# Merging the routing and expert phases into one block, with semaphore waits in place of the block boundary, and a new schedule for the low-part weight subtractions

A Trainium2 kernel in raw Bass, reviewed for correctness before it was run.

## The reference

~~~python
import numpy as np
import jax
import jax.numpy as jnp
def _softmax(x, axis=-1):
    return jax.nn.softmax(x, axis=axis)
def _gelu(x):
    return jax.nn.gelu(x, approximate=True)
def _silu(x):
    return jax.nn.silu(x)
def _sigmoid(x):
    return jax.nn.sigmoid(x)
def _layernorm(x, axis=-1, eps=1e-05):
    m = jnp.mean(x, axis=axis, keepdims=True)
    v = jnp.var(x, axis=axis, keepdims=True)
    return (x - m) / jnp.sqrt(v + eps)
def _scatter_add(tgt, idx, src, axis=0):
    return tgt.at[idx].add(src)
def _segment_sum(src, seg, n):
    return jax.ops.segment_sum(src, seg, n)
kernel_name = 'mk_adaln_d1_jaxref_r8_5782fc'
def setup_inputs(seed: int=0):
    np.random.seed(seed)
    _w = jnp.asarray
    def _L0_attn_setup():
        import jax, jax.numpy as jnp
        import numpy as np
        EMBED_DIM = 256
        NUM_HEADS = 16
        HEAD_DIM = EMBED_DIM // NUM_HEADS
        WINDOW = 64
        CHUNK = WINDOW
        SCALE = 1.0 / float(np.sqrt(HEAD_DIM))
        def _sliding_window_attention(q, k, v):
            B, H, S, D = q.shape
            C = CHUNK
            nc = S // C
            qc = q.reshape(B, H, nc, C, D)
            kp = jnp.pad(k, ((0, 0), (0, 0), (C, 0), (0, 0))).reshape(B, H, nc + 1, C, D)
            vp = jnp.pad(v, ((0, 0), (0, 0), (C, 0), (0, 0))).reshape(B, H, nc + 1, C, D)
            kc = jnp.concatenate([kp[:, :, :-1], kp[:, :, 1:]], axis=-2)
            vc = jnp.concatenate([vp[:, :, :-1], vp[:, :, 1:]], axis=-2)
            qa = jnp.arange(C)
            ka = jnp.arange(2 * C)
            diff = C + qa[:, None] - ka[None, :]
            base = (diff >= 0) & (diff <= WINDOW)
            kv_pos = (jnp.arange(nc)[:, None] - 1) * C + ka[None, :]
            mask = base[None, :, :] & (kv_pos >= 0)[:, None, :]
            scores = jnp.einsum('bhncd,bhnkd->bhnck', qc, kc) * SCALE
            scores = jnp.where(mask[None, None], scores, -jnp.inf)
            attn = jax.nn.softmax(scores, axis=-1)
            out = jnp.einsum('bhnck,bhnkd->bhncd', attn, vc)
            return out.reshape(B, H, S, D)
        key = jax.random.key(seed)
        k1, k2, k3 = jax.random.split(key, 3)
        B, S, E = (2, 512, EMBED_DIM)
        x = jax.random.normal(k1, (B, S, E), dtype=jnp.float32)
        w_qkv = jax.random.normal(k2, (3 * E, E), dtype=jnp.float32) * (1.0 / np.sqrt(E))
        w_out = jax.random.normal(k3, (E, E), dtype=jnp.float32) * (1.0 / np.sqrt(E))
        return {'x': x, 'w_qkv': w_qkv, 'w_out': w_out}
    _L0_attn_in = _L0_attn_setup()
    def _L0_ffn_setup():
        import jax, jax.numpy as jnp
        import numpy as np
        from jax import lax
        H = 256
        I = 176
        E = 16
        K = 4
        ISH = 2 * I
        B, S = (4, 256)
        def _router(xf, rg_w, ru_w, extra_scale, extra_bias):
            g = xf @ rg_w.T
            u = xf @ ru_w.T
            scores = jnp.abs(u * jax.nn.silu(g))
            probs = jax.nn.softmax(scores.astype(jnp.float32), axis=-1)
            biased = probs + extra_bias[None, :]
            _, idx = lax.top_k(biased, K)
            orig = 1.0 + probs * extra_scale[None, :]
            w = jnp.take_along_axis(orig, idx, axis=1).astype(xf.dtype)
            return (w, idx)
        key = jax.random.key(seed)
        ks = jax.random.split(key, 12)
        sc = 0.02
        return {'x': jax.random.normal(ks[0], (B, S, H), dtype=jnp.float32), 'rg_w': jax.random.normal(ks[1], (E, H), dtype=jnp.float32) * sc, 'ru_w': jax.random.normal(ks[2], (E, H), dtype=jnp.float32) * sc, 'extra_scale': jnp.zeros((E,), dtype=jnp.float32), 'extra_bias': jnp.zeros((E,), dtype=jnp.float32), 'Wg': jax.random.normal(ks[3], (E, I, H), dtype=jnp.float32) * sc, 'Wu': jax.random.normal(ks[4], (E, I, H), dtype=jnp.float32) * sc, 'Wd': jax.random.normal(ks[5], (E, H, I), dtype=jnp.float32) * sc, 'Sg': jax.random.normal(ks[6], (ISH, H), dtype=jnp.float32) * sc, 'Su': jax.random.normal(ks[7], (ISH, H), dtype=jnp.float32) * sc, 'Sd': jax.random.normal(ks[8], (H, ISH), dtype=jnp.float32) * sc}
    _L0_ffn_in = _L0_ffn_setup()
    _L0_c = _w((lambda *s: np.random.randn(*s).astype(np.float32) * 0.05)(1, 256))
    _L0_wmod = _w((lambda *s: np.random.randn(*s).astype(np.float32) * 0.05)(256, 6 * 256) * 256 ** (-0.5))
    _d = {'L0_attn_x': _L0_attn_in['x'], 'L0_attn_w_qkv': _L0_attn_in['w_qkv'], 'L0_attn_w_out': _L0_attn_in['w_out'], 'L0_ffn_rg_w': _L0_ffn_in['rg_w'], 'L0_ffn_ru_w': _L0_ffn_in['ru_w'], 'L0_ffn_extra_scale': _L0_ffn_in['extra_scale'], 'L0_ffn_extra_bias': _L0_ffn_in['extra_bias'], 'L0_ffn_Wg': _L0_ffn_in['Wg'], 'L0_ffn_Wu': _L0_ffn_in['Wu'], 'L0_ffn_Wd': _L0_ffn_in['Wd'], 'L0_ffn_Sg': _L0_ffn_in['Sg'], 'L0_ffn_Su': _L0_ffn_in['Su'], 'L0_ffn_Sd': _L0_ffn_in['Sd'], 'L0_c': _L0_c, 'L0_wmod': _L0_wmod}
    _x0 = _d['L0_attn_x']
    _d['L0_attn_x'] = jax.random.normal(jax.random.fold_in(jax.random.key(seed), 1), (1, 2048, 256), dtype=_x0.dtype)
    del _x0
    return _d
def reference(L0_attn_x, L0_attn_w_qkv, L0_attn_w_out, L0_ffn_rg_w, L0_ffn_ru_w, L0_ffn_extra_scale, L0_ffn_extra_bias, L0_ffn_Wg, L0_ffn_Wu, L0_ffn_Wd, L0_ffn_Sg, L0_ffn_Su, L0_ffn_Sd, L0_c, L0_wmod):
    def _L0_attn_ref(x, w_qkv, w_out):
        import jax, jax.numpy as jnp
        import numpy as np
        EMBED_DIM = 256
        NUM_HEADS = 16
        HEAD_DIM = EMBED_DIM // NUM_HEADS
        WINDOW = 64
        CHUNK = WINDOW
        SCALE = 1.0 / float(np.sqrt(HEAD_DIM))
        def _sliding_window_attention(q, k, v):
            B, H, S, D = q.shape
            C = CHUNK
            nc = S // C
            qc = q.reshape(B, H, nc, C, D)
            kp = jnp.pad(k, ((0, 0), (0, 0), (C, 0), (0, 0))).reshape(B, H, nc + 1, C, D)
            vp = jnp.pad(v, ((0, 0), (0, 0), (C, 0), (0, 0))).reshape(B, H, nc + 1, C, D)
            kc = jnp.concatenate([kp[:, :, :-1], kp[:, :, 1:]], axis=-2)
            vc = jnp.concatenate([vp[:, :, :-1], vp[:, :, 1:]], axis=-2)
            qa = jnp.arange(C)
            ka = jnp.arange(2 * C)
            diff = C + qa[:, None] - ka[None, :]
            base = (diff >= 0) & (diff <= WINDOW)
            kv_pos = (jnp.arange(nc)[:, None] - 1) * C + ka[None, :]
            mask = base[None, :, :] & (kv_pos >= 0)[:, None, :]
            scores = jnp.einsum('bhncd,bhnkd->bhnck', qc, kc) * SCALE
            scores = jnp.where(mask[None, None], scores, -jnp.inf)
            attn = jax.nn.softmax(scores, axis=-1)
            out = jnp.einsum('bhnck,bhnkd->bhncd', attn, vc)
            return out.reshape(B, H, S, D)
        B, S, E = x.shape
        H, D = (NUM_HEADS, HEAD_DIM)
        qkv = x @ w_qkv.T
        qkv = qkv.reshape(B, S, 3, H, D).transpose(2, 0, 3, 1, 4)
        q, k, v = (qkv[0], qkv[1], qkv[2])
        o = _sliding_window_attention(q, k, v)
        o = o.transpose(0, 2, 1, 3).reshape(B, S, E)
        return o @ w_out.T
    def _L0_ffn_ref(x, rg_w, ru_w, extra_scale, extra_bias, Wg, Wu, Wd, Sg, Su, Sd):
        import jax, jax.numpy as jnp
        import numpy as np
        from jax import lax
        H = 256
        I = 176
        E = 16
        K = 4
        ISH = 2 * I
        B, S = (4, 256)
        def _router(xf, rg_w, ru_w, extra_scale, extra_bias):
            g = xf @ rg_w.T
            u = xf @ ru_w.T
            scores = jnp.abs(u * jax.nn.silu(g))
            probs = jax.nn.softmax(scores.astype(jnp.float32), axis=-1)
            biased = probs + extra_bias[None, :]
            _, idx = lax.top_k(biased, K)
            orig = 1.0 + probs * extra_scale[None, :]
            w = jnp.take_along_axis(orig, idx, axis=1).astype(xf.dtype)
            return (w, idx)
        shape = x.shape
        xf = x.reshape(-1, H)
        w, idx = _router(xf, rg_w, ru_w, extra_scale, extra_bias)
        coeff = jnp.einsum('tk,tke->te', w, jax.nn.one_hot(idx, E, dtype=w.dtype))
        def step(y, ew):
            wg, wu, wd, c = ew
            h = jax.nn.silu(xf @ wg.T) * (xf @ wu.T)
            return (y + h @ wd.T * c[:, None], None)
        y0 = jnp.zeros_like(xf)
        y, _ = lax.scan(step, y0, (Wg, Wu, Wd, coeff.T))
        z = jax.nn.silu(xf @ Sg.T) * (xf @ Su.T) @ Sd.T
        return (y + z).reshape(shape)
    x = L0_attn_x
    mod = (_silu(L0_c) @ L0_wmod).reshape(L0_c.shape[0], 6, 1, -1)
    sa, ca, ga, sb, cb, gb = (mod[:, 0], mod[:, 1], mod[:, 2], mod[:, 3], mod[:, 4], mod[:, 5])
    ga = (2 * (ga >= 0) - 1) * jnp.maximum(jnp.abs(ga), 0.25)
    gb = (2 * (gb >= 0) - 1) * jnp.maximum(jnp.abs(gb), 0.25)
    h = _layernorm(x, axis=-1) * (1 + ca) + sa
    x = x + ga * _L0_attn_ref(h, L0_attn_w_qkv, L0_attn_w_out)
    h = _layernorm(x, axis=-1) * (1 + cb) + sb
    x = x + gb * _L0_ffn_ref(h, L0_ffn_rg_w, L0_ffn_ru_w, L0_ffn_extra_scale, L0_ffn_extra_bias, L0_ffn_Wg, L0_ffn_Wu, L0_ffn_Wd, L0_ffn_Sg, L0_ffn_Su, L0_ffn_Sd)
    return x
_drawn_inputs = setup_inputs
def setup_inputs(seed=0):
    import zlib
    import numpy as np
    out = dict(_drawn_inputs(seed))
    spreads = {'L0_ffn_extra_scale': (0.0, 0.8), 'L0_ffn_extra_bias': (0.0, 0.8)}
    factors = {'L0_ffn_rg_w': 8.0,
     'L0_ffn_ru_w': 8.0,
     'L0_ffn_Wg': 8.0,
     'L0_ffn_Wu': 8.0,
     'L0_ffn_Wd': 8.0,
     'L0_ffn_Sg': 8.0,
     'L0_ffn_Su': 8.0,
     'L0_ffn_Sd': 8.0}
    for name, (base, spread) in spreads.items():
        noise = np.random.default_rng([zlib.crc32(name.encode()), seed]).standard_normal(out[name].shape)
        drawn = base * np.exp(spread * noise) if base else spread * noise
        out[name] = jnp.asarray(drawn.astype(out[name].dtype))
    for name, factor in factors.items():
        out[name] = (out[name] * factor).astype(out[name].dtype)
    return out
~~~

## The kernel before

This version passed the check below.

Parts that the change does not touch are left out, as marked.

~~~python
from contextlib import ExitStack
import concourse.bass as bass
from concourse import mybir
P = 128
S_LEN, D = 2048, 256
HEADS, DH = 16, 16
CH = 64
KD = D // P
TILES = S_LEN // P
GROUPS = TILES // 2
NE, TOPK, FI = 16, 4, 176
FH = FI // 2
SH_I = 2 * FI
SH_K = -(-SH_I // P)
EPS = 1e-5
SCALE = 1.0 / DH ** 0.5
BIG = 2.0 ** 100
HALF = 2 * DH
VALID = 3 * HALF
MASKS = 2 * (CH - 1)
WIN = 3 * CH
CAP = S_LEN + P
STEPS = (S_LEN * TOPK + NE * (P - 1)) // P
ONE_V = 2 * DH
VC = ONE_V + 1
WIDE = 3
UNROLL, HEAD, TAIL = 24, 18, 13
STEPS_RUN = HEAD + TAIL + -(-(STEPS - HEAD - TAIL) // UNROLL) * UNROLL
FIRST = NE // 2
W_GU, W_DN = KD * 2 * FI, 2 * D
TB_PAD, TB_COL = 2, 20
L1_OPS, L2_OPS = 16, 16
R_OPS, P_OPS, RP_OPS = 20, 4, 9
W_EXP = W_GU + W_DN
HW = D + 2 * NE
IDS = D + NE
HI_IN_TAIL, HI_AHEAD, LO_AHEAD = 11, 13, 5
LOW_STEPS = (0, 1, 3, 4, 5, 7, 8, 9, 11, 12, 13)
PLACES = TOPK * S_LEN
LD = 3 * 16
F32 = mybir.dt.float32
F32R = mybir.dt.float32r
U32 = mybir.dt.uint32
I32 = mybir.dt.int32
ALU = mybir.AluOpType
ACT = mybir.ActivationFunctionType
AX = mybir.AxisListType
def plain(eng):
    eng.nop(nofuse=True)
def each_tile(body):
    for n in range(TILES):
        body(n, n % 4, n // 2, n // 4)
def for_steps(eng, body, count):
    for s in range(HEAD):
        body(s, s, s // 4, s == 0, s == HEAD - 1)
    with eng.Fori(0, (count - HEAD - TAIL) // UNROLL) as j:
        for u in range(UNROLL):
            body(UNROLL * j + HEAD + u, (HEAD + u) % UNROLL, UNROLL // 4 * j + (HEAD + u) // 4, u == 0, u == UNROLL - 1)
    for s in range(count - TAIL, count):
        body(s, s % UNROLL, s // 4, s == count - TAIL, s == count - 1)
def runs(n, low, high=None):
    return not isinstance(n, int) or (n >= low and (high is None or n <= high))
class Chain:
# ... lines 64 to 101 left out
def split_hi(eng, T, e):
    eng.activation(T["gu_hi"][:, e, :], T["raw"][:, e, 0:W_GU], ACT.Copy).then_inc(T["w_hi2"], 1)
    eng.activation(T["dn_hi"][0:FH, e, :], T["raw"][0:FH, e, W_GU:W_EXP], ACT.Copy).then_inc(T["w_hi2"], 1)
def fill_up(nc, eng, A, T, low, high):
    for e in range(low, high):
        row = eng.value_load(T["pad_i"][0:1, e:e + 1])
        row = nc.s_assert_within(row, 0, NE * CAP, skip_runtime_bounds_check_because="a count of at most 2048 rows")
        eng.dma_start(T["xs_scr"][bass.ds(row, P), :], A["pads"][e * P:(e + 1) * P, :]).then_inc(T["pad_st"], 16)
def load_raw(eng, A, T, low, high, loaded):
    at = slice(low, high)
    eng.dma_start(T["raw"][:, at, 0:W_GU], A["egu"][:, at].rearrange("p e k x -> p e (k x)")).then_inc(loaded, 16)
    eng.dma_start(T["raw"][0:FH, at, W_GU:W_EXP], A["ed"][:, at].rearrange("p e k x -> p e (k x)")).then_inc(loaded, 16)
def project_qkv(nc, A, T, ctx, own):
    def sb(name, shape, dt=F32):
        return ctx.enter_context(nc.sbuf_tensor(name, shape, dt))
    def pb(name, shape):
        return ctx.enter_context(nc.psum_tensor(name, shape, F32))
    def sem(name):
        return own.enter_context(nc.semaphore(name))
# ... lines 121 to 158 left out
    TH = [pb(f"TH{i}", [P, 512]) for i in range(2)]
    QB = [pb(f"QB{i}", [P, 512]) for i in range(4)]
    VB = [pb(f"VB{i}", [P, 512]) for i in range(2)]
# ... lines 162 to 172 left out
    T.update(valid_set=valid_set, k_ld=k_ld, e_ld=e_ld, z_st=z_st, cst=cst, mod_cp=mod_cp, wo_lo=wo_lo, qk_lo=qk_lo, qk_st=qk_st,
             q0_ld=q0_ld, k0_ld=k0_ld, k1_ld=k1_ld, v_mm=v_mm, v_ev=v_ev)
    block = T["block"]
    x_t = A["x"].rearrange("(c n q) d -> n c q d", c=2, n=TILES)
    def for_groups(eng, body):
        for g in range(GROUPS):
            body(g, g % 2, g // 2)
    @block.sync
    def _(eng):
        eng.dma_start(c_in[:, :], A["c"]).then_inc(c_ld, 16)
# ... lines 183 to 221 left out
        for_groups(eng, group)
    @block.scalar
    def _(eng):
        for j, w in enumerate(("wq", "wk", "wv", "wo")):
# ... lines 226 to 256 left out
        def group(g, u, i):
# ... lines 258 to 266 left out
            if g == GROUPS - 1:
# ... lines 268 to 270 left out
                for c in range(2):
                    eng.activation(T["Q2"][0][:, :, c, :], T["QC"][:, :, 0, :], ACT.Copy,
                                   scale=T["half"][0:VALID + 1, c:c + 1]).then_inc(T["q_spread"], 1)
            for j in range(2):
                eng.wait_ge(v_mm, 2 * g + j + 1)
# ... lines 276 to 281 left out
        for_groups(eng, group)
    @block.gpsimd
    def _(eng):
        for i in range(2):
# ... lines 286 to 318 left out
        for_groups(eng, group)
    @block.vector
    def _(eng):
        def f(ap):
# ... lines 323 to 405 left out
        for_groups(eng, group)
    @block.tensor
    def _(eng):
        def modulation(b, bank):
# ... lines 410 to 462 left out
def attention_and_routing(nc, A, T, ctx, own):
    def sb(name, shape, dt=F32):
        return ctx.enter_context(nc.sbuf_tensor(name, shape, dt))
    def pb(name, shape):
        return ctx.enter_context(nc.psum_tensor(name, shape, F32))
    def sem(name):
        return own.enter_context(nc.semaphore(name))
# ... lines 470 to 498 left out
    onehot = sb("onehot", [P, 2, 2, TOPK, NE])
    ohs = sb("ohs", [P, 2, TOPK, NE])
    rank_f = sb("rank_f", [P, 2, NE])
    mask_e = sb("mask_e", [P, 2, 2, NE], F32R)
    msum = sb("msum", [P, 2, 2, NE], F32R)
    tab = sb("tab", [P, 8, NE])
    tab2 = sb("tab2", [P, 2, NE, NE])
    col = sb("col", [P, 8])
    entry_c = sb("entry_c", [P, 2])
    h2, slot_u, disp = T["h2"], T["slot_u"], T["disp"]
    count, steps_c, pad_i, step_i = T["count"], T["steps_c"], T["pad_i"], T["step_i"]
    X, Y = pb("X", [P, 512]), pb("Y", [P, 512])
    SB = [pb(f"SB{i}", [P, 512]) for i in range(2)]
    TB = [pb(f"TB{i}", [P, 512]) for i in range(2)]
    O = pb("O", [P, 2, 512])
    first, xres_ld = sem("first"), sems("xres_ld", 4)
    q_ld, keys_ld, q_spread, kv_zero = sem("q_ld"), sems("keys_ld", 2), T["q_spread"], sem("kv_zero")
    s_mm, s_red, mt_mm, mt_cp = sem("s_mm"), sem("s_red"), sem("mt_mm"), sem("mt_cp")
    mm_ld = sems("mm_ld", 2)
    st_mm, exp_done, pv_mm, nrm = sem("st_mm"), sem("exp_done"), sem("pv_mm"), sem("nrm")
    to_mm, oT_hi, oT_lo, out_mm, res_done = sem("to_mm"), sem("oT_hi"), sem("oT_lo"), sem("out_mm"), sem("res_done")
    ln2_dve, ln2_act, ln2_mod, h2_ready = [sem(x) for x in ("ln2_dve", "ln2_act", "ln2_mod", "h2_ready")]
    th2_mm, h2T_hi, h2T_lo = sem("th2_mm"), sem("h2T_hi"), sem("h2T_lo")
    x1_st, h2_st = sems("x1_st", 4), sems("h2_st", 2)
    r_mm, r_act, r_dve, r_pool, rank_mm, p_dve = [sem(x) for x in ("r_mm", "r_act", "r_dve", "r_pool", "rank_mm", "p_dve")]
    cnt_mm, cnt_cp, tb, col_mm, step_tab = [sem(x) for x in ("cnt_mm", "cnt_cp", "tb", "col_mm", "step_tab")]
    block = T["block"]
    x_t = A["x"].rearrange("(c n q) d -> n c q d", c=2, n=TILES)
    LAST, PAIRS = TILES - 1, TILES // 2
    def slots(p):
        return slice(4, 6) if p == PAIRS - 1 else slice(2 * (p % 2), 2 * (p % 2) + 2)
    def modulate(eng, p, sent):
        eng.wait_ge(ln2_act, 2 * p + 2)
        if runs(p, 1):
            eng.wait_ge(h2_ready, p)
        eng.tensor_tensor(h2t[:, :, :], xn2[:, :, :], mod[:, 3:4, :].broadcast_to([P, 2, D]), ALU.mult).then_inc(ln2_mod, 1)
        eng.wait_ge(ln2_mod, p + 1)
        if sent is not None:
            eng.wait_ge(h2_st[p % 2], 32 * sent + 32)
            for j in range(2):
                eng.wait_ge(disp[2 * (p % 2) + j], 16 * TOPK * sent + 16)
        eng.tensor_tensor(h2[:, slots(p), 0:D], h2t[:, :, :], mod[:, 2:3, :].broadcast_to([P, 2, D]), ALU.add).then_inc(h2_ready, 1)
    def weights(eng, g, n):
        par = g % 2
        c = Chain(eng, r_pool, RP_OPS * g + RP_OPS)
        k_of = [onehot[:, par, :, k, :] for k in range(TOPK)]
        eng.wait_ge(r_pool, RP_OPS * g + RP_OPS)
        eng.wait_ge(r_dve, R_OPS * g + R_OPS)
        c.mark(eng.tensor_tensor(rw[:, 0], rt[:, 7, :, :], esc[:, 0:1, :].broadcast_to([P, 2, NE]), ALU.mult)).wait(True)
        c.mark(eng.tensor_scalar(rw[:, 1], rw[:, 0], 1.0, None, ALU.add)).wait()
        c.mark(eng.tensor_tensor(h2[:, slots(g), D:IDS], mask_e[:, par].bitcast(F32), rw[:, 1], ALU.mult))
# ... lines 550 to 555 left out
        assert c.k == RP_OPS
    @block.sync
    def _(eng):
        for t in range(4):
# ... lines 560 to 588 left out
        def queries_in(g):
            eng.wait_ge(q_spread, 4 * g)
            if not isinstance(g, int):
                plain(eng)
# ... lines 593 to 600 left out
        def tile(n, t, e, i):
# ... lines 602 to 617 left out
            if isinstance(n, int) and n < 4:
                for x in range(FIRST // 4 * n, FIRST // 4 * (n + 1)):
                    eng.dma_start(T["raw"][:, x, 0:W_GU], A["egu"][:, x].rearrange("p k x -> p (k x)")).then_inc(T["w_first"], 16)
                    eng.dma_start(T["raw"][0:FH, x, W_GU:W_EXP], A["ed"][:, x].rearrange("p k x -> p (k x)")).then_inc(T["w_first"], 16)
        each_tile(tile)
        keep_x1(LAST, 3)
        keep_h2(PAIRS - 1, 1)
        eng.wait_ge(tb, TB_PAD)
        fill_up(nc, eng, A, T, 0, 11)
        for t in range(4):
            eng.wait_ge(x1_st[t], 32 * (TILES // 4) + 32)
            if t < 2:
                eng.wait_ge(h2_st[t], 32 * (PAIRS // 2) + 32)
                eng.wait_ge(disp[t], 16 * TOPK * (TILES // 4) + 16)
    @block.scalar
    def _(eng):
        def max_out(n, e, p2):
# ... lines 635 to 659 left out
        def spread(n, t, c, count):
            if count is not None:
                eng.wait_ge(q_ld, LD * count)
            if runs(n, 4):
                eng.wait_ge(st_mm, 4 * n - 12)
            eng.activation(Q2[t][:, :, c, :], QC[:, :, t % 2, :], ACT.Copy, scale=half[0:VALID + 1, c:c + 1]).then_inc(q_spread, 1)
        def exps(n, q):
            eng.wait_ge(st_mm, 4 * n + q + 1)
# ... lines 668 to 702 left out
        eng.wait_ge(pv_mm, 4 * TILES)
        load_raw(eng, A, T, FIRST, FIRST + 4, T["w_rest"])
        load_raw(eng, A, T, FIRST + 4, NE - 1, T["w_rest"])
        router_exp(PAIRS - 2, 0)
        normalise_x1(PAIRS - 1, 1)
        router_exp(PAIRS - 2, 1)
        eng.wait_ge(T["w_first"], 32 * FIRST)
        split_hi(eng, T, 0)
        h2_hi(PAIRS - 1)
# ... lines 712 to 716 left out
        for e in range(4, FIRST):
            split_hi(eng, T, e)
        eng.wait_ge(tb, TB_PAD)
        fill_up(nc, eng, A, T, 11, NE)
        eng.wait_ge(T["w_rest"], 64)
        for e in range(FIRST, HI_IN_TAIL):
            split_hi(eng, T, e)
    @block.gpsimd
    def _(eng):
        eng.nop(nofuse=True).then_inc(r_pool, RP_OPS)
# ... lines 727 to 759 left out
        for g in (PAIRS - 2, PAIRS - 1):
            for j in range(2):
                dispatch(g, j)
    @block.vector
    def _(eng):
        def f(ap):
# ... lines 766 to 874 left out
        def steps_table():
            c = Chain(eng, tb, 0)
            n_t, cum, before, shift, pads = [tab[:, i, :] for i in range(5)]
            part, nothing, j128 = steps_c[:, 0:1], steps_c[:, 1:2], steps_c[:, 2:2 + NE]
            e_row, e_cap = iota_e[:, 0, :], iota_e[:, 1, :]
            def over(ap, outer):
                return (ap.unsqueeze(2) if outer else ap.unsqueeze(1)).broadcast_to([P, NE, NE])
            eng.wait_ge(cnt_cp, 1)
            eng.wait_ge(T["z_st"], 32)
            c.mark(eng.tensor_tensor(pads, e_cap, count[:, :], ALU.add)).wait()
# ... lines 885 to 904 left out
            assert c.k == TB_COL
            eng.wait_ge(col_mm, 1)
            eng.tensor_copy(step_i[:, :, :], TB[1][0:1, 0:2 * P].rearrange("p (a x) -> p a x", a=2)).then_inc(step_tab, 1)
        eng.memset(msum[:, 0, 0, :].bitcast(F32), 0.0).then_inc(first, 1)
        for q in range(4):
# ... lines 910 to 961 left out
        place(PAIRS - 1)
        eng.wait_ge(cnt_mm, 1)
        eng.tensor_copy(count[:, :], TB[0][:, 0:NE]).then_inc(cnt_cp, 1)
        steps_table()
    @block.tensor
    def _(eng):
        def keys(par, head, j):
# ... lines 969 to 1031 left out
        eng.nop(nofuse=True).then_inc(rank_mm, 1)
        eng.wait_ge(q_spread, 2)
        eng.wait_ge(T["cst"], 9)
        eng.wait_ge(T["k0_ld"], 2 * LD)
# ... lines 1036 to 1038 left out
        transpose_max(0, 0)
        eng.wait_ge(q_spread, 4)
        scores(1, 1, 0)
        scores(1, 1, 1)
        def tile(n, t, e, i):
# ... lines 1044 to 1084 left out
            if runs(n, 0, TILES - 3):
                eng.wait_ge(q_spread, 2 * n + 6)
                if n == 0:
                    eng.wait_ge(T["k1_ld"], 2 * LD)
# ... lines 1089 to 1107 left out
        ranks(PAIRS - 1, 1, SB[1])
        eng.matmul(TB[0][:, 0:NE], tri[:, 1, :], msum[:, 0, 0, :], start=True, stop=True).then_inc(cnt_mm, 1)
        eng.wait_ge(tb, TB_COL)
        for a in range(2):
            mm = eng.matmul(TB[1][0:1, a * P:(a + 1) * P], entry_c[:, a:a + 1], ident[:, :], start=True, stop=True)
        mm.then_inc(col_mm, 1)
def experts_and_output(nc, A, T, out, ctx, own):
    def sb(name, shape, dt=F32):
        return ctx.enter_context(nc.sbuf_tensor(name, shape, dt))
    def pb(name, shape):
        return ctx.enter_context(nc.psum_tensor(name, shape, F32))
    def sem(name):
        return own.enter_context(nc.semaphore(name))
# ... lines 1121 to 1124 left out
    NS = STEPS_RUN
    to_add, planes, gu_hi, dn_hi, w_hi2 = [T[x] for x in ("to_add", "planes", "gu_hi", "dn_hi", "w_hi2")]
    with ExitStack() as early:
        sgu_raw = early.enter_context(nc.sbuf_tensor("sgu_raw", [P, KD, 2, SH_I], F32))
        sdn_raw = early.enter_context(nc.sbuf_tensor("sdn_raw", [P, SH_K, D], F32))
# ... lines 1130 to 1132 left out
    sdn_hi = sb("sdn_hi", [P, SH_K, D], F32R)
    x_st = sb("x_st", [P, 4, HW])
    coef = sb("coef", [P, UNROLL])
    ids_st = sb("ids_st", [P, UNROLL], I32)
    xT = sb("xT", [P, 2, 2, KD, P], F32R)
    g_act = sb("g_act", [P, 2, SH_I])
    h_act = sb("h_act", [P, 2, SH_K * P])
    aT = sb("aT", [P, 2, 2, SH_K, P], F32R)
    y_st = sb("y_st", [P, 2, D])
    XT = [pb(f"XT{i}", [P, 512]) for i in range(2)]
    GU = [pb(f"GU{i}", [P, 512]) for i in range(2)]
    HT = [pb(f"HT{i}", [P, 512]) for i in range(2)]
    YP = [pb(f"YP{i}", [P, 512]) for i in range(2)]
    sgu_ld, sdn_ld, w_last = sem("sgu_ld"), sem("sdn_ld"), sem("w_last")
    w_rest, pad_st = T["w_rest"], T["pad_st"]
    sh_hi, sh_lo, sdn_gb, h_zero = sem("sh_hi"), sem("sh_lo"), sem("sdn_gb"), sem("h_zero")
    gu_lo, dn_lo = sem("gu_lo"), sem("dn_lo")
    xs_ld = sems("xs_ld", 4)
    xt_mm, xT_hi2, xT_lo2 = sem("xt_mm"), sem("xT_hi2"), sem("xT_lo2")
    gu_mm, silu, gated = sem("gu_mm"), sem("silu"), sem("gated")
    ht_mm, aT_hi, aT_lo = sem("ht_mm"), sem("aT_hi"), sem("aT_lo")
    y_mm, y_out, picked = sem("y_mm"), sem("y_out"), sem("picked")
    sent = T["sent"]
    four_ld, add_ld, fold, z_fold = sems("four_ld", TILES // 2), sems("add_ld", 4), sem("fold"), sem("z_fold")
    z_late, final, o_out = sem("z_late"), sem("final"), sem("o_out")
    block = ctx.enter_context(nc.Block())
    def results(s8):
        return y_st[:, s8, :] if s8 < 2 else h2[:, s8 - 2, 0:D]
    def step_entry(eng, a, s, most):
        value = eng.value_load(step_i[0:1, a, bass.ds(s, 1)])
        return nc.s_assert_within(value, 0, most, skip_runtime_bounds_check_because="the table's entries are bounded where it is made")
    def gu_of(tensor, e, k):
        return tensor[:, bass.ds(e, 1), k * 2 * FI:(k + 1) * 2 * FI].rearrange("p o x -> p (o x)")
    def dn_of(tensor, e, k):
        at = W_GU if tensor is lo else 0
        return tensor[0:FH, bass.ds(e, 1), at + k * D:at + (k + 1) * D].rearrange("p o x -> p (o x)")
    def tile_of(scr, n):
        return scr.rearrange("(p n) d -> n p d", n=TILES)[n]
    KEPT = 2
    LOADED = (1, 0, 2, 3, 4, 5, 6, 7)
    def load_add(eng, q):
        at = slice(4 * q, 4 * q + 4)
        eng.dma_start(to_add[:, at, :], T["x1_scr"].rearrange("(p n) d -> p n d", p=P)[:, at, :]).then_inc(add_ld[q], 16)
    def load_planes(eng, g):
        at = slice(2 * g, 2 * g + 2)
        eng.dma_start(planes[:, at], ys[0:PLACES, :].rearrange("(p n k) d -> p n k d", p=P, k=TOPK)[:, at]).then_inc(four_ld[g], 16)
    @block.sync
    def _(eng):
        def load_h2(n):
            eng.wait_ge(xt_mm, NS + n - 3)
            if n < 4:
                eng.wait_ge(picked, NS + n - 3)
            t = (NS + n) % 4
            eng.dma_start(x_st[:, t, 0:D], tile_of(T["h2_scr"], n)).then_inc(xs_ld[t], 16)
        def load_x(s, t):
            if runs(s, 4):
                eng.wait_ge(xt_mm, s - 3)
                plain(eng)
                eng.wait_ge(picked, s - 3)
                plain(eng)
            row = step_entry(eng, 0, s, NE * CAP + 3 * P)
            eng.dma_start(x_st[:, t, :], xs[bass.ds(row, P), :]).then_inc(xs_ld[t], 16)
        eng.wait_ge(pad_st, 16 * NE)
        for t in range(4):
            eng.wait_ge(T["disp"][t], 16 * TOPK * (TILES // 4) + 16)
        for s in range(4):
            load_x(s, s)
        def step(s, r, i, first, last):
            if runs(s, 0, NS - 5):
                load_x(s + 4, r % 4)
            else:
                load_h2(s - (NS - 4))
        for_steps(eng, step, NS)
        def store_out(g):
            at = slice(2 * g, 2 * g + 2)
            eng.dma_start(out.rearrange("(p n) d -> p n d", p=P)[:, at, :], to_add[:, at, :]).then_inc(o_out, 16)
        eng.wait_ge(gu_mm, NS)
        load_add(eng, 0)
        for n in range(4, TILES):
            load_h2(n)
        for k, g in enumerate(LOADED):
            eng.wait_ge(final, k + 1)
            store_out(g)
        eng.wait_ge(o_out, 16 * (TILES // 2))
    @block.scalar
    def _(eng):
        def x_hi(w, p2):
            eng.wait_ge(xt_mm, w + 1)
            if runs(w, 2):
                eng.wait_ge(gu_mm, w - 1)
            eng.activation(xT[:, p2, 0, :, :], XT[p2][:, 0:D].rearrange("p (k x) -> p k x", k=KD), ACT.Copy).then_inc(xT_hi2, 1)
        def gate(w, p2, bank, width):
            eng.wait_ge(gu_mm, w + 1)
            if runs(w, 2):
                eng.wait_ge(gated, w - 1)
            eng.activation(g_act[:, p2, 0:width], bank[:, 0:width], ACT.Silu).then_inc(silu, 1)
        def a_hi(w, p2, rows, k):
            eng.wait_ge(ht_mm, w + 1)
            if runs(w, 2):
                eng.wait_ge(y_mm, w - 1)
            eng.activation(aT[0:rows, p2, 0, 0:k, :], HT[p2][0:rows, 0:k * P].rearrange("p (k x) -> p k x", k=k),
                           ACT.Copy).then_inc(aT_hi, 1)
        for e in range(HI_IN_TAIL, HI_AHEAD):
            split_hi(eng, T, e)
        x_hi(0, 0)
        x_hi(1, 1)
        def pick(s, r):
            entry = step_entry(eng, 1, s, NE - 1)
            eng.activation(coef[:, r:r + 1], x_st[:, r % 4, bass.ds(D + entry, 1)], ACT.Copy)
            eng.activation(ids_st[:, r:r + 1], x_st[:, r % 4, bass.ds(IDS + entry, 1)].bitcast(I32), ACT.Copy).then_inc(picked, 1)
        for s in range(2):
            pick(s, s)
        def step(s, r, i, first, last):
            p2 = r % 2
            gate(s, p2, GU[p2], FI)
            x_hi(s + 2, p2)
            if runs(s, 1):
                a_hi(s - 1, 1 - p2, FH, 2)
            if runs(s, 0, NS - 3):
                pick(s + 2, (r + 2) % UNROLL)
            if isinstance(s, int) and HI_AHEAD + s < NE:
                if HI_AHEAD + s == NE - 1:
                    eng.wait_ge(w_last, 32)
                split_hi(eng, T, HI_AHEAD + s)
            if isinstance(s, int) and NS - 4 <= s < NS - 2:
                k = s - (NS - 4)
                eng.wait_ge(sgu_ld, 16)
                eng.activation(sgu_hi[:, k, :, :], sgu_raw[:, k, :, :], ACT.Copy).then_inc(sh_hi, 1)
            if isinstance(s, int) and s == NS - 2:
                eng.wait_ge(sdn_gb, 1)
                eng.activation(sdn_hi[:, :, :], sdn_raw[:, :, :], ACT.Copy).then_inc(sh_hi, 1)
        for_steps(eng, step, NS)
        for n in range(TILES):
            p2 = (NS + n) % 2
            gate(NS + n, p2, GU[0], SH_I)
            if n < TILES - 2:
                x_hi(NS + n + 2, p2)
            if n == 0:
                a_hi(NS - 1, 1 - p2, FH, 2)
            else:
                a_hi(NS + n - 1, 1 - p2, P, SH_K)
        a_hi(NS + TILES - 1, (NS + TILES - 1) % 2, P, SH_K)
    @block.gpsimd
    def _(eng):
        def dn_low(e):
            eng.wait_ge(w_hi2, 2 * e + 2)
            eng.tensor_tensor(lo[0:FH, e, W_GU:W_EXP], raw[0:FH, e, W_GU:W_EXP],
                              dn_hi[0:FH, e, :].bitcast(F32), ALU.subtract).then_inc(dn_lo, 1)
        for e in range(3):
            dn_low(e)
        load_raw(eng, A, T, NE - 1, NE, w_last)
        eng.dma_start(sgu_raw[:, :, :, :], A["sgu"]).then_inc(sgu_ld, 16)
        eng.dma_start(sdn_raw[:, :, :], A["sd"]).then_inc(sdn_ld, 16)
        for e in range(3, FIRST):
            dn_low(e)
        for p in range(2):
            eng.wait_ge(sent[p], 32)
        def step(s, r, i, first, last):
            q = r // 2 % 2
            if r % 2 == 0 and runs(s, 4):
                eng.wait_ge(sent[q], 32 * i + 32)
                plain(eng)
            eng.wait_ge(y_out, s + 1)
            plain(eng)
            eng.indirect_dma_start(ys, bass.IndirectOffsetOnAxis(ap=ids_st[:, r:r + 1].bitcast(U32), axis=0), results(r % 8),
                                   None).then_inc(sent[q], 16)
            if isinstance(s, int) and FIRST + s < NE:
                dn_low(FIRST + s)
        for_steps(eng, step, NS)
        eng.wait_ge(y_mm, NS)
        for p in range(2):
            eng.wait_ge(sent[p], 32 + 16 * len([s for s in range(NS) if s // 2 % 2 == p]))
        for n, g in enumerate(LOADED):
            load_planes(eng, g)
            if 1 <= n <= 3:
                load_add(eng, n)
        k = 0
        for n in range(KEPT, TILES):
# ... lines 1311 to 1314 left out
            for a, b in ((planes[:, n, 0:2, :], planes[:, n, 2:4, :]), (planes[:, n, 0, :], planes[:, n, 1, :]),
# ... lines 1316 to 1319 left out
                k += 1
    @block.vector
    def _(eng):
        def x_lo(w, p2):
# ... lines 1324 to 1339 left out
                eng.wait_ge(sent[r // 2 % 2], 32 * i)
            eng.scalar_tensor_tensor(out=results(r % 8), in0=YP[r % 2][:, 0:D], scalar=coef[:, r:r + 1], in1=gb[:, :],
                                     op0=ALU.mult, op1=ALU.mult).then_inc(y_out, 1)
        def keep_late(n):
            eng.wait_ge(y_mm, NS + n + 1)
            eng.wait_ge(add_ld[n // 4], 16)
            eng.tensor_tensor(to_add[:, n, :], YP[(NS + n) % 2][:, 0:D], to_add[:, n, :], ALU.add).then_inc(z_late, 1)
        def add_late(n):
            eng.wait_ge(y_mm, NS + n + 1)
            eng.wait_ge(fold, 3 * (n - KEPT) + 3)
            done = eng.tensor_tensor(to_add[:, n, :], YP[(NS + n) % 2][:, 0:D], planes[:, n, 0, :], ALU.add)
            done.then_inc(final if n % 2 else z_late, 1)
        def add_kept(k, g):
            at = slice(2 * g, 2 * g + 2)
            eng.wait_ge(four_ld[g], 16)
            eng.tensor_tensor(planes[:, at, 0:2, :], planes[:, at, 0:2, :], planes[:, at, 2:4, :], ALU.add).then_inc(z_fold, 1)
            eng.wait_ge(z_fold, 2 * k + 1)
            eng.tensor_tensor(planes[:, at, 0, :], planes[:, at, 0, :], planes[:, at, 1, :], ALU.add).then_inc(z_fold, 1)
            eng.wait_ge(z_fold, 2 * k + 2)
            eng.wait_ge(z_late, KEPT)
            eng.tensor_tensor(to_add[:, at, :], to_add[:, at, :], planes[:, at, 0, :], ALU.add).then_inc(final, 1)
        def gu_low(e):
            eng.wait_ge(w_hi2, 2 * e + 1)
            eng.tensor_tensor(lo[:, e, 0:W_GU], raw[:, e, 0:W_GU], gu_hi[:, e, :].bitcast(F32), ALU.subtract).then_inc(gu_lo, 1)
        eng.memset(h_act[:, :, SH_I:SH_K * P], 0.0).then_inc(h_zero, 1)
        for e in range(3):
            gu_low(e)
        x_lo(0, 0)
        x_lo(1, 1)
        for e in range(3, LO_AHEAD):
            gu_low(e)
        def step(s, r, i, first, last):
            p2 = r % 2
            gating(s, p2, GU[p2][:, FI:2 * FI], FI)
            x_lo(s + 2, p2)
            if runs(s, 2):
                y_gate(s - 2, (r - 2) % UNROLL, i if r % 4 >= 2 else i - 1)
            if runs(s, 1):
                a_lo(s - 1, 1 - p2, FH, 2)
            if isinstance(s, int) and s in LOW_STEPS:
                gu_low(LO_AHEAD + LOW_STEPS.index(s))
            if isinstance(s, int) and s == NS - 4:
                eng.wait_ge(sdn_ld, 16)
                eng.tensor_tensor(sdn_raw[:, :, :], sdn_raw[:, :, :],
                                  gb[:, :].unsqueeze(1).broadcast_to([P, SH_K, D]), ALU.mult).then_inc(sdn_gb, 1)
            if isinstance(s, int) and NS - 3 <= s < NS - 1:
                k = s - (NS - 3)
                eng.wait_ge(sh_hi, k + 1)
                eng.tensor_tensor(sgu_lo[:, k, :, :], sgu_raw[:, k, :, :], sgu_hi[:, k, :, :].bitcast(F32),
                                  ALU.subtract).then_inc(sh_lo, 1)
            if isinstance(s, int) and s == NS - 1:
                eng.wait_ge(sh_hi, 3)
                eng.tensor_tensor(sdn_lo[:, :, :], sdn_raw[:, :, :], sdn_hi[:, :, :].bitcast(F32), ALU.subtract).then_inc(sh_lo, 1)
        for_steps(eng, step, NS)
        for n in range(TILES):
            p2 = (NS + n) % 2
# ... lines 1396 to 1413 left out
        add_late(TILES - 1)
    @block.tensor
    def _(eng):
        def transpose_x(w, t, count):
# ... lines 1418 to 1428 left out
        def shared_gate_up(w, p2):
            eng.wait_ge(xT_lo2, w + 1)
            eng.wait_ge(gated, w)
            if w == NS:
                eng.wait_ge(sh_lo, KD)
            for u in range(2):
                mm = three(eng, GU[u][:, 0:SH_I], [x_pairs(p2, k) + (sgu_hi[:, k, u, :], sgu_lo[:, k, u, :]) for k in range(KD)])
            mm.then_inc(gu_mm, 1)
        def shared_down(w, p2):
            eng.wait_ge(aT_lo, w + 1)
            if w == NS:
                eng.wait_ge(sh_lo, KD + 1)
            three(eng, YP[p2][:, 0:D], [(aT[:, p2, 0, k, :], aT[:, p2, 1, k, :], sdn_hi[:, k, :], sdn_lo[:, k, :])
                                        for k in range(SH_K)]).then_inc(y_mm, 1)
        def gate_up(w, p2, e):
            eng.wait_ge(xT_lo2, w + 1)
            three(eng, GU[p2][:, 0:2 * FI],
                  [x_pairs(p2, k) + (gu_of(gu_hi, e, k), gu_of(lo, e, k)) for k in range(KD)]).then_inc(gu_mm, 1)
        def down(w, p2, e):
            eng.wait_ge(aT_lo, w + 1)
            three(eng, YP[p2][:, 0:D],
                  [(aT[0:FH, p2, 0, k, :], aT[0:FH, p2, 1, k, :], dn_of(dn_hi, e, k), dn_of(lo, e, k))
                   for k in range(2)]).then_inc(y_mm, 1)
        def load_entry(s):
            return step_entry(eng, 1, s, NE - 1)
        transpose_x(0, 0, 1)
        transpose_x(1, 1, 1)
        entry = {}
        def step(s, r, i, first, last):
            w, p2, t = s, r % 2, r % 4
            if isinstance(s, int) and s < NE:
                eng.wait_ge(gu_lo, s + 1)
            if first:
                entry.clear()
                entry[0] = load_entry(s)
            k = len(entry) - 1
            gate_up(w, p2, entry[k])
            before = entry[k - 2] if k >= 2 else load_entry(s - 2) if runs(s, 2) else None
            if not last:
                entry[k + 1] = load_entry(s + 1)
            transpose_x(w + 2, (t + 2) % 4, i + (2 if t >= 2 else 1))
            if isinstance(s, int) and 2 <= s < NE + 2:
                eng.wait_ge(dn_lo, s - 1)
            if runs(s, 2):
                down(w - 2, p2, before)
            if runs(s, 1):
                transpose_a(w - 1, 1 - p2, FH, 2)
        for_steps(eng, step, NS)
        for n in range(TILES):
            w, p2 = NS + n, (NS + n) % 2
            shared_gate_up(w, p2)
            if n < TILES - 2:
                transpose_x(w + 2, (w + 2) % 4, (w + 2) // 4 + 1)
            if n < 2:
                down(w - 2, p2, load_entry(w - 2))
            else:
                shared_down(w - 2, p2)
            if n == 0:
                transpose_a(w - 1, 1 - p2, FH, 2)
            else:
                transpose_a(w - 1, 1 - p2, P, SH_K)
        transpose_a(NS + TILES - 1, p2, P, SH_K)
        for w in (NS + TILES - 2, NS + TILES - 1):
            shared_down(w, w % 2)
def program(nc, A, out):
    with ExitStack() as keep:
        T = {}
        for name, shape in (("q_scr", (GROUPS, 2, 2, 2, P, P)), ("k_scr", (GROUPS, 2, 2, 2, P, WIN)),
                            ("x1_scr", (S_LEN, D)), ("h2_scr", (S_LEN, D)), ("xs_scr", (NE * CAP + 4 * P, HW)),
                            ("ys_scr", (PLACES + (NE + 4) * P, D))):
            T[name] = nc.dram_tensor(name, shape, F32).ap()
        for name, shape, dt in (("ident", [P, P], F32), ("iota_e", [P, 2, NE], F32), ("gb", [P, D], F32), ("count", [P, NE], F32),
                                ("h2", [P, 6, HW], F32), ("ids", [P, TILES], F32),
                                ("steps_c", [P, 2 + NE], F32), ("pad_i", [P, NE], I32), ("step_i", [1, 2, P], I32),
                                ("slot_u", [P, 2, 2, TOPK], U32)):
            T[name] = keep.enter_context(nc.sbuf_tensor(name, shape, dt))
        T["disp"] = [keep.enter_context(nc.semaphore(f"disp{t}")) for t in range(4)]
        for name in ("w_first", "w_rest", "pad_st", "w_hi2", "q_spread"):
            T[name] = keep.enter_context(nc.semaphore(name))
        T["sent"] = [keep.enter_context(nc.semaphore(f"sent{p}")) for p in range(2)]
        with ExitStack() as last_use:
            T["to_add"] = last_use.enter_context(nc.sbuf_tensor("to_add", [P, TILES, D], F32))
        for name, shape in (("gu_hi", [P, NE, W_GU]), ("dn_hi", [P, NE, W_DN])):
            T[name] = keep.enter_context(nc.sbuf_tensor(name, shape, F32R))
        gu_place, dn_place = [T[x][:, :, :].rearrange("p e x -> p (e x)") for x in ("gu_hi", "dn_hi")]
        rows, q_size, k_size = VALID + 1, HEADS * 2 * CH, HEADS * WIN
        T["Q2"] = [gu_place[0:rows, i * q_size:(i + 1) * q_size].rearrange("p (h c x) -> p h c x", h=HEADS, c=2) for i in (3, 0, 1, 2)]
        T["w_hl"] = gu_place[:, 0:KD * 6 * D].rearrange("p (k l x) -> p k l x", k=KD, l=2)
        at = KD * 6 * D
        T["hT"] = gu_place[:, at:at + 8 * KD * WIN].rearrange("p (b k l c x) -> p b k l c x", b=2, k=KD, l=2, c=2)
        at = 4 * q_size
        T["MM"] = [gu_place[0:MASKS + 1, at:at + HEADS * P]]
        at = at + HEADS * P
        T["wo_hl"] = gu_place[:, at:at + KD * 2 * D].rearrange("p (k l x) -> p k l x", k=KD, l=2)
        T["K2"] = [dn_place[0:rows, i * k_size:(i + 1) * k_size].rearrange("p (h x) -> p h x", h=HEADS) for i in range(2)]
        T["QC"] = dn_place[0:rows, 2 * k_size:2 * k_size + q_size].rearrange("p (h j x) -> p h j x", h=HEADS, j=2)
        place = keep.enter_context(ExitStack())
        raw = place.enter_context(nc.sbuf_tensor("raw", [P, NE, W_EXP], F32))
        flat = raw[:, :, :].rearrange("p e x -> p (e x)")
        at_v, at_x1 = FIRST * W_EXP, FIRST * W_EXP + (TILES * HEADS + WIDE - 1) * VC
        T["raw"], T["lent"] = raw, flat[:, 0:at_v]
        T["VW"] = flat[:, at_v:at_x1].rearrange("p (h x) -> p h x", x=VC)
        T["x1"] = flat[:, at_x1:at_x1 + 4 * D].rearrange("p (t d) -> p t d", t=4)
        with ExitStack() as shared:
            for name, shape, dt in (("mod", [P, 4, D], F32), ("esc", [P, 2, NE], F32),
                                    ("mask_key", [MASKS + 1, P], F32R), ("mask_qry", [MASKS, P], F32R),
                                    ("tri", [P, 2, P], F32R), ("r_hl", [P, KD, 2, 2 * NE], F32R),
                                    ("half", [P, 2], F32)):
                T[name] = shared.enter_context(nc.sbuf_tensor(name, shape, dt))
            T["MM"].append(shared.enter_context(nc.sbuf_tensor("MM_1", [MASKS + 1, HEADS * P], F32R)))
            T["block"] = shared.enter_context(nc.Block())
            with ExitStack() as ctx:
                project_qkv(nc, A, T, ctx, keep)
            with ExitStack() as ctx:
                attention_and_routing(nc, A, T, ctx, keep)
        place.close()
        with ExitStack() as last_use:
            T["planes"] = last_use.enter_context(nc.sbuf_tensor("planes", [P, TILES, TOPK, D], F32))
        T["lo"] = keep.enter_context(nc.sbuf_tensor("lo", [P, NE, W_EXP], F32R))
        with ExitStack() as ctx:
            experts_and_output(nc, A, T, out, ctx, keep)
def constants():
    import numpy as np
    q, r = np.arange(CH), np.arange(CH - 1)
    masks = np.zeros((MASKS + 1, 2, P), np.float32)
    masks[r, 0, r] = 1
    masks[CH - 1 + r, 0, CH + 1 + r] = 1
    masks[MASKS, 0, :] = 1
    hidden = np.concatenate([q[None, :] > r[:, None], q[None, :] <= r[:, None]], 0)
    masks[:MASKS, 1, :] = np.where(np.concatenate([hidden, hidden], 1), -BIG, 0.0)
    tris = np.zeros((P, 2, P), np.float32)
    tris[:, 0, :] = np.triu(np.ones((P, P)), 1)
    tris[:, 1, :] = 1
    halves = (np.arange(P)[:, None] // DH % 2 == np.arange(2)[None, :]).astype(np.float32)
    e = np.arange(NE, dtype=np.float32)
    iotas = np.broadcast_to(np.stack([e, e * CAP]), (P, 2, NE))
    w = np.arange(P)[:, None]
    steps = np.concatenate([w, NE * CAP + P * (w % 4), np.tile(P * e, (P, 1))], 1)
# ... lines 1567 to 1593 left out
def kernel(**inputs):
# ... lines 1595 to 1599 left out
    A = {name[3:]: nc.dram_tensor(name, a.shape, mybir.dt.from_np(a.dtype), kind="ExternalInput").ap()
         for name, a in arrays.items()}
    out = nc.dram_tensor("out_x", (S_LEN, D), F32, kind="ExternalOutput").ap()
# ... lines 1603 to 1606 left out
~~~

## The change

The change opens one `nc.Block()` around the whole program, so the engines no longer meet at a barrier between routing and the expert steps. Each engine can start expert preparation (weight splitting, low parts, shared-weight loads) as soon as its own routing work ends. `step_tab` and `cnt_cp` become program-wide semaphores that guard the step table and the memory reused by the late loads. Ten `gu_low` subtractions now run ahead of the step loop, and the other six are spread over steps 0 to 10.

~~~diff
--- before.py
+++ after.py
@@ -33,10 +33,10 @@
 R_OPS, P_OPS, RP_OPS = 20, 4, 9
 W_EXP = W_GU + W_DN
 HW = D + 2 * NE
 IDS = D + NE
-HI_IN_TAIL, HI_AHEAD, LO_AHEAD = 11, 13, 5
-LOW_STEPS = (0, 1, 3, 4, 5, 7, 8, 9, 11, 12, 13)
+HI_IN_TAIL, HI_AHEAD, LO_AHEAD = 11, 13, 10
+LOW_STEPS = (0, 2, 4, 6, 8, 10)
 PLACES = TOPK * S_LEN
 LD = 3 * 16
 F32 = mybir.dt.float32
 F32R = mybir.dt.float32r
@@ -520,9 +520,10 @@
     ln2_dve, ln2_act, ln2_mod, h2_ready = [sem(x) for x in ("ln2_dve", "ln2_act", "ln2_mod", "h2_ready")]
     th2_mm, h2T_hi, h2T_lo = sem("th2_mm"), sem("h2T_hi"), sem("h2T_lo")
     x1_st, h2_st = sems("x1_st", 4), sems("h2_st", 2)
     r_mm, r_act, r_dve, r_pool, rank_mm, p_dve = [sem(x) for x in ("r_mm", "r_act", "r_dve", "r_pool", "rank_mm", "p_dve")]
-    cnt_mm, cnt_cp, tb, col_mm, step_tab = [sem(x) for x in ("cnt_mm", "cnt_cp", "tb", "col_mm", "step_tab")]
+    cnt_mm, tb, col_mm = [sem(x) for x in ("cnt_mm", "tb", "col_mm")]
+    cnt_cp, step_tab = T["cnt_cp"], T["step_tab"]
     block = T["block"]
     x_t = A["x"].rearrange("(c n q) d -> n c q d", c=2, n=TILES)
     LAST, PAIRS = TILES - 1, TILES // 2
     def slots(p):
@@ -1154,9 +1155,9 @@
     y_mm, y_out, picked = sem("y_mm"), sem("y_out"), sem("picked")
     sent = T["sent"]
     four_ld, add_ld, fold, z_fold = sems("four_ld", TILES // 2), sems("add_ld", 4), sem("fold"), sem("z_fold")
     z_late, final, o_out = sem("z_late"), sem("final"), sem("o_out")
-    block = ctx.enter_context(nc.Block())
+    block = T["block"]
     def results(s8):
         return y_st[:, s8, :] if s8 < 2 else h2[:, s8 - 2, 0:D]
     def step_entry(eng, a, s, most):
         value = eng.value_load(step_i[0:1, a, bass.ds(s, 1)])
@@ -1191,8 +1192,9 @@
                 eng.wait_ge(picked, s - 3)
                 plain(eng)
             row = step_entry(eng, 0, s, NE * CAP + 3 * P)
             eng.dma_start(x_st[:, t, :], xs[bass.ds(row, P), :]).then_inc(xs_ld[t], 16)
+        eng.wait_ge(T["step_tab"], 1)
         eng.wait_ge(pad_st, 16 * NE)
         for t in range(4):
             eng.wait_ge(T["disp"][t], 16 * TOPK * (TILES // 4) + 16)
         for s in range(4):
@@ -1239,8 +1241,9 @@
         def pick(s, r):
             entry = step_entry(eng, 1, s, NE - 1)
             eng.activation(coef[:, r:r + 1], x_st[:, r % 4, bass.ds(D + entry, 1)], ACT.Copy)
             eng.activation(ids_st[:, r:r + 1], x_st[:, r % 4, bass.ds(IDS + entry, 1)].bitcast(I32), ACT.Copy).then_inc(picked, 1)
+        eng.wait_ge(T["step_tab"], 1)
         for s in range(2):
             pick(s, s)
         def step(s, r, i, first, last):
             p2 = r % 2
@@ -1279,8 +1282,9 @@
             eng.tensor_tensor(lo[0:FH, e, W_GU:W_EXP], raw[0:FH, e, W_GU:W_EXP],
                               dn_hi[0:FH, e, :].bitcast(F32), ALU.subtract).then_inc(dn_lo, 1)
         for e in range(3):
             dn_low(e)
+        eng.wait_ge(T["cnt_cp"], 1)
         load_raw(eng, A, T, NE - 1, NE, w_last)
         eng.dma_start(sgu_raw[:, :, :, :], A["sgu"]).then_inc(sgu_ld, 16)
         eng.dma_start(sdn_raw[:, :, :], A["sd"]).then_inc(sdn_ld, 16)
         for e in range(3, FIRST):
@@ -1361,14 +1365,12 @@
         def gu_low(e):
             eng.wait_ge(w_hi2, 2 * e + 1)
             eng.tensor_tensor(lo[:, e, 0:W_GU], raw[:, e, 0:W_GU], gu_hi[:, e, :].bitcast(F32), ALU.subtract).then_inc(gu_lo, 1)
         eng.memset(h_act[:, :, SH_I:SH_K * P], 0.0).then_inc(h_zero, 1)
-        for e in range(3):
+        for e in range(LO_AHEAD):
             gu_low(e)
         x_lo(0, 0)
         x_lo(1, 1)
-        for e in range(3, LO_AHEAD):
-            gu_low(e)
         def step(s, r, i, first, last):
             p2 = r % 2
             gating(s, p2, GU[p2][:, FI:2 * FI], FI)
             x_lo(s + 2, p2)
@@ -1450,8 +1452,9 @@
                   [(aT[0:FH, p2, 0, k, :], aT[0:FH, p2, 1, k, :], dn_of(dn_hi, e, k), dn_of(lo, e, k))
                    for k in range(2)]).then_inc(y_mm, 1)
         def load_entry(s):
             return step_entry(eng, 1, s, NE - 1)
+        eng.wait_ge(T["step_tab"], 1)
         transpose_x(0, 0, 1)
         transpose_x(1, 1, 1)
         entry = {}
         def step(s, r, i, first, last):
@@ -1502,11 +1505,13 @@
                                 ("steps_c", [P, 2 + NE], F32), ("pad_i", [P, NE], I32), ("step_i", [1, 2, P], I32),
                                 ("slot_u", [P, 2, 2, TOPK], U32)):
             T[name] = keep.enter_context(nc.sbuf_tensor(name, shape, dt))
         T["disp"] = [keep.enter_context(nc.semaphore(f"disp{t}")) for t in range(4)]
-        for name in ("w_first", "w_rest", "pad_st", "w_hi2", "q_spread"):
+        for name in ("w_first", "w_rest", "pad_st", "w_hi2", "q_spread", "step_tab", "cnt_cp"):
             T[name] = keep.enter_context(nc.semaphore(name))
         T["sent"] = [keep.enter_context(nc.semaphore(f"sent{p}")) for p in range(2)]
+        whole = keep.enter_context(ExitStack())
+        T["block"] = whole.enter_context(nc.Block())
         with ExitStack() as last_use:
             T["to_add"] = last_use.enter_context(nc.sbuf_tensor("to_add", [P, TILES, D], F32))
         for name, shape in (("gu_hi", [P, NE, W_GU]), ("dn_hi", [P, NE, W_DN])):
             T[name] = keep.enter_context(nc.sbuf_tensor(name, shape, F32R))
@@ -1535,9 +1540,8 @@
                                     ("tri", [P, 2, P], F32R), ("r_hl", [P, KD, 2, 2 * NE], F32R),
                                     ("half", [P, 2], F32)):
                 T[name] = shared.enter_context(nc.sbuf_tensor(name, shape, dt))
             T["MM"].append(shared.enter_context(nc.sbuf_tensor("MM_1", [MASKS + 1, HEADS * P], F32R)))
-            T["block"] = shared.enter_context(nc.Block())
             with ExitStack() as ctx:
                 project_qkv(nc, A, T, ctx, keep)
             with ExitStack() as ctx:
                 attention_and_routing(nc, A, T, ctx, keep)
~~~

## The check

The check is the build for the chip, then a run in the instruction-level simulator with its race detector on. The run must end, and the outputs must be finite and agree with the reference within bounds. The ways it can end:

A. it passes
B. a data race: two accesses to the same memory (SBUF, PSUM or DRAM) that nothing orders, a PSUM bank conflict among them
C. a semaphore race: a wait that different increments can meet, or an increment or clear that is not ordered with a wait and can change what the wait sees
D. deadlock or hang: instructions wait on each other for ever, whether the build finds the cycle, the simulator stops, or the run times out
E. NaN or inf turns up in an output or on the way
F. wrong values: finite, but they differ from the reference by more than the check allows
G. a read of memory that was never written or still holds another tile's data, or an access out of bounds
H. the build refuses the kernel: no space, an operand or instruction that the hardware rules do not allow, or a check of the builder such as low-precision accumulation
I. the chip stops the program with an error

## The review, before the run

The removed block boundary ordered every routing access by compute, or by a DMA that an engine had waited for, before every expert access. Each cross-phase reuse now needs its own semaphore path.

**Step table.** `step_i` is written by the vector copy that increments `step_tab`. Sync, scalar and tensor all wait for `step_tab` before their first `step_entry`. GpSimd does not read the table. Safe.

**PSUM.** By allocation order XT, GU, HT and YP fall on X/Y, SB, TB and O. The first new PE write follows `step_tab` and the `xs_ld` loads. By then the vector work is done, and the scalar reads of PSUM appear to feed it. Safe.

**DRAM scratch and `h2`.** Sync still waits for `pad_st`, `disp`, `h2_st` and `x1_st` before its first `load_x`. Reads of `xs`, and the later result writes into `h2`, follow from those loads. Safe.

**Weight splits.**
- `split_hi(11)` and `split_hi(12)` overwrite Q2, MM, K2 and QC places. Scalar has already waited for `pv_mm` at `4 * TILES`, so the score matmuls are finished.
- `w_rest` at 64 covers experts 8 to 14.
- `gu_low` and `dn_low` work in place over `raw`, behind `w_hi2`.

**Low-part counts.**
- Ten early `gu_low` calls plus six in `LOW_STEPS` make 16, which is NE.
- Tensor step 10 needs `gu_lo` 11, given by vector step 0. Step 15 needs 16, given by vector step 10.
- Expert 13 at vector step 6 needs `w_hi2` 27, from scalar step 0. Expert 15 at step 10 needs scalar step 2 and `w_last`. No cycle.

**Shared-weight loads.** `sgu_raw` and `sdn_raw` land on `mod`, `esc`, the masks, `tri`, `r_hl`, `half` and part of `MM_1`. The last `tri` read is the matmul behind `cnt_mm`, so `cnt_cp` covers it. `esc` is read by GpSimd itself, in a waited chain, and by Vector ahead of `cnt_cp`. Safe.

**`load_raw(eng, A, T, NE - 1, NE, w_last)`, the place that deserves the least trust.**
- Expert 15 of `raw` occupies flat columns 18240 to 19455.
- `at_x1` is 8·1216 + 258·33 = 18242, and `x1` takes 4·256 columns up to 19266. All four `x1` slots therefore lie inside expert 15's place.
- The gate/up load covers slots 0 and 1 and part of slot 2. The down load covers the rest on rows 0 to 87.
- Sync's `keep_x1` stores read those slots by DMA and count on `x1_st[t]`.
- The visible wait for the last four stores is sync's closing `eng.wait_ge(x1_st[t], 32 * (TILES // 4) + 32)`. It stands after `eng.wait_ge(tb, TB_PAD)`, which itself comes after `cnt_cp`.
- GpSimd now waits only for `cnt_cp`, which follows the compute chain: normalise, route, rank, count. That chain proves the compute reads of `x1` are done. It does not prove that the stores have finished reading.
- A wait for slot reuse would cover earlier tiles only, since tiles 12 to 15 have no successor.
- Stores on the sync queue and a load on the GpSimd queue have no order without a completion semaphore, as the Trainium skill's page "DMA: Bandwidth & Descriptors" states.
- In time the stores probably finish long before, so values would likely be right. A detector that looks for an ordering path should still report the pair. The old barrier supplied this order.

**`h_act` memset.** Vector clears columns 352 to 383 of both halves right after `step_tab`. GpSimd's last `weights` may still be reading `rt`, `rw`, `mask_e` or `onehot`, and no visible vector wait covers the final `r_pool`. Whether the addresses meet depends on allocations not shown. This is a second possible race.

**Block lifetime.** Semaphores entered in `keep` after `whole` now close before the block does. That is harmless if closing only frees the number.

**Numerics.** The arithmetic is unchanged, and the early `gu_low` calls read finished data.

Chances: A 24%, B 64%, C 4%, D 2%, E 1%, F 1%, G 1%, H 2%, I 1%.

Forecast: B

## The result

The version failed with a data race.

~~~text
RaceCondition: Single-core race (core 0)
WRITE(raw) without proper synchronization with prior op READ(raw) that updates x1_st2 to 144, but this WRITE only waited on x1_st2 >= 128. Both are SDMA packets (numbered per (queue, engine) ring, over the whole run, in the order their producers registered them): prior is packets on HWDGE queue of SP (qSPDynamicHW) engines 0,1,2,3,4,5,6,7,8,9,10,11,12,13,14,15 (#237 on engine 0); current is packets on SWDGE queue 0 (qPoolDynamic) engines 0,1,2,3,4,5,6,7,8,9,10,11,12,13,14,15 (#72 on engine 0): different DMA queues, and nothing but a waited semaphore orders packets across queues. Remedy: wait t [cut]
Prior Instruction I-1722 :  SP DMACopy out=[dt.float32@x1_scr_set+229376:[[256, 64], [1, 256]]] in=[dt.float32@raw_set+18754:[[19456, 64], [1, 256]]] queue=qSPDynamicHW mode=Copy oob_is_err=True cce_op=AluOpType.bypass single_packet=False ant_dge_precooked=False  update:S[x1_st2]+=16
Current Instruction I-8078 :  PL DMACopy wait:S[cnt_cp]>=1 out=[dt.float32@raw_set+18240:[[19456, 128], [1, 704]]] in=[dt.float32@in_egu_set+10560:[[11264, 128], [1, 704]]] queue=qPoolDynamic mode=Copy oob_is_err=True cce_op=AluOpType.bypass single_packet=False ant_dge_precooked=False  update:S[w_last]+=16
~~~

## The repair

A later version passed the same check. Against the failing version:

~~~diff
--- before.py
+++ after.py
@@ -514,18 +514,19 @@
     first, xres_ld = sem("first"), sems("xres_ld", 4)
     q_ld, keys_ld, q_spread, kv_zero = sem("q_ld"), sems("keys_ld", 2), T["q_spread"], sem("kv_zero")
     s_mm, s_red, mt_mm, mt_cp = sem("s_mm"), sem("s_red"), sem("mt_mm"), sem("mt_cp")
     mm_ld = sems("mm_ld", 2)
     st_mm, exp_done, pv_mm, nrm = sem("st_mm"), sem("exp_done"), sem("pv_mm"), sem("nrm")
     to_mm, oT_hi, oT_lo, out_mm, res_done = sem("to_mm"), sem("oT_hi"), sem("oT_lo"), sem("out_mm"), sem("res_done")
     ln2_dve, ln2_act, ln2_mod, h2_ready = [sem(x) for x in ("ln2_dve", "ln2_act", "ln2_mod", "h2_ready")]
     th2_mm, h2T_hi, h2T_lo = sem("th2_mm"), sem("h2T_hi"), sem("h2T_lo")
     x1_st, h2_st = sems("x1_st", 4), sems("h2_st", 2)
+    T["x1_st"] = x1_st
     r_mm, r_act, r_dve, r_pool, rank_mm, p_dve = [sem(x) for x in ("r_mm", "r_act", "r_dve", "r_pool", "rank_mm", "p_dve")]
     cnt_mm, tb, col_mm = [sem(x) for x in ("cnt_mm", "tb", "col_mm")]
     cnt_cp, step_tab = T["cnt_cp"], T["step_tab"]
     block = T["block"]
     x_t = A["x"].rearrange("(c n q) d -> n c q d", c=2, n=TILES)
     LAST, PAIRS = TILES - 1, TILES // 2
     def slots(p):
         return slice(4, 6) if p == PAIRS - 1 else slice(2 * (p % 2), 2 * (p % 2) + 2)
     def modulate(eng, p, sent):
@@ -1278,18 +1279,20 @@
     @block.gpsimd
     def _(eng):
         def dn_low(e):
             eng.wait_ge(w_hi2, 2 * e + 2)
             eng.tensor_tensor(lo[0:FH, e, W_GU:W_EXP], raw[0:FH, e, W_GU:W_EXP],
                               dn_hi[0:FH, e, :].bitcast(F32), ALU.subtract).then_inc(dn_lo, 1)
         for e in range(3):
             dn_low(e)
         eng.wait_ge(T["cnt_cp"], 1)
+        for t in range(4):
+            eng.wait_ge(T["x1_st"][t], 32 * (TILES // 4) + 32)
         load_raw(eng, A, T, NE - 1, NE, w_last)
         eng.dma_start(sgu_raw[:, :, :, :], A["sgu"]).then_inc(sgu_ld, 16)
         eng.dma_start(sdn_raw[:, :, :], A["sd"]).then_inc(sdn_ld, 16)
         for e in range(3, FIRST):
             dn_low(e)
         for p in range(2):
             eng.wait_ge(sent[p], 32)
         def step(s, r, i, first, last):
             q = r // 2 % 2
~~~

## Which parts matter

Each of these was run through the same check:

- only the part of the repair at lines 523 to 523 (from `r_mm, r_act, r_dve, r_pool, rank_mm, p_dve = [sem(x) for x in ("r_mm",`) of the failing version: failed with a data race, as before

## Why

The failing access is GpSimd's late load of the last expert, `load_raw(eng, A, T, NE - 1, NE, w_last)`. Its destination shares SBUF with the `x1` slots. `W_EXP` is 704 + 512 = 1216, so expert 15 of `raw` starts at flat column 15 · 1216 = 18240.

`at_x1` is 8 · 1216 + 258 · 33 = 18242. Slot t of `x1` starts at 18242 + 256t, so slot 2 holds columns 18754 to 19009. The gate/up half of the load writes columns 18240 to 18943. The overlap with slot 2 is columns 18754 to 18943. The message shows both starts: `raw_set+18754` for the read and `raw_set+18240` for the write.

The read is a store of `x1` to `x1_scr`. Its DRAM offset is 229376 / 256 = row 896, which is 14 · 64. It is therefore the first half of tile 14, the last user of slot 2.

Sync's closing wait asks for `32 * (TILES // 4) + 32` = 160 on each `x1_st`. Four tiles use a slot and each gives two increments of 16, which makes 128 of the 160; the other 32 must come from code that is left out. The value before tile 14's stores is then 160 - 32 = 128. The first of these raises it to 144 and the second to 160. The message says that the write is ordered only after 128. The wait that gave GpSimd this 128 is not printed; a slot-reuse wait before tile 14 was written would have that value.

Before the change, the expert phase had its own block. Sync reached the end of the earlier block only after its `x1_st` waits, and GpSimd's load stood beyond that boundary. The change replaces the new block with `block = T["block"]` and puts `eng.wait_ge(T["cnt_cp"], 1)` before the load.

`cnt_cp` marks the copy of the row counts, the end of a compute chain. That chain does not contain the completion of the last `x1` stores. Sync's own waits on `x1_st` order what sync does afterwards, and GpSimd's load waits for nothing that comes after them. The store runs on `qSPDynamicHW` and the load on `qPoolDynamic`, so queue order does not help either.

The repair adds, after the `cnt_cp` wait,
`for t in range(4):` / `eng.wait_ge(T["x1_st"][t], 32 * (TILES // 4) + 32)`.
The value 160 is the full total of each semaphore, so it can be met only when both last stores of every slot are complete. This is a real cure: the write is now issued after the reads have ended. The waits name all four slots, and each slot is overwritten: slots 0 and 1 and columns 18754 to 18943 of slot 2 lie under the gate/up load, and the rest of slot 2 and slot 3 under the down load on rows 0 to 87.

`T["x1_st"] = x1_st` only carries the list to the later function. Run alone, it failed with a data race, as before, so the waits do the work. The waits without that line were not run; they would find no `T["x1_st"]`. The two shared-weight loads follow the new waits in code, but no run shows that they needed them.

The `gu_low` schedule and the `step_tab` waits have no part in the fault: the repair leaves them as they are, and that version passed.

The evidence does not settle why slot 2 was reported rather than slot 0 or 1, which the load also covers. Nor does it settle whether waits on fewer than four slots would pass (not run).

## On a chip

The chip could do the harm that the detector warns of: the Trainium skill's page "DMA: Bandwidth & Descriptors" says that DMAs are ordered for a kernel only by the completion semaphore, so the load may overwrite `x1` before the store has read it, and expert weights would then reach `x1_scr` and the residual in the output. Whether the timing ever lets this happen is not shown. The store has no data dependence on the count and is probably finished much earlier, so the harm may be rare, but no run on a chip shows it.

## The review in hindsight

The forecast and the named place were both right. The deciding step was to lay the columns out with numbers, "All four `x1` slots therefore lie inside expert 15's place", and then to ask what `cnt_cp` proves: "It does not prove that the stores have finished reading."

The remark that a slot-reuse wait "would cover earlier tiles only, since tiles 12 to 15 have no successor" fits the message, which reports a known value of 128 against an update to 144 by tile 14's store.

One secondary suspicion did not hold. The `h_act` memset was called "a second possible race". The repaired version leaves that memset in place and passed, so the check found no race there. The review did mark it as depending on allocations that were not shown.

## What to carry to other kernels

When a block boundary is replaced by semaphores, list every buffer that the later phase overwrites, and for each one find the last accesses by every engine and DMA queue, DMA stores included. A semaphore at the end of the compute chain does not by itself show that a store of the same data has finished reading. Check that the engine that issues the overwrite waits, itself or through a chain of waits, for the store's own completion semaphore at the count that includes the last store. A wait for that store on another engine does not order the overwrite unless the issuing engine in turn waits for something done after it.
